# A change to a kernel

A Trainium2 kernel in raw Bass. Each change is traced through the code before it is run; then its result is given, and at the end why.

## The inputs

From the reference program:

~~~python
kernel_name = 'mk_gps_d2_gnn_r16_a26f34'
~~~

The reference program's inputs, by name, type and shape:

~~~text
x: float32 [3125, 256]
src: int32 [100000]
dst: int32 [100000]
edge_weight: float32 [100000]
L0_gnn_W_self: float32 [256, 256]
L0_gnn_W_neighbor: float32 [256, 256]
L0_gnn_bias: float32 [256]
L0_mix_W_qkv: float32 [256, 768]
L0_mix_b_qkv: float32 [768]
L0_mix_W_out: float32 [256, 256]
L0_mix_b_out: float32 [256]
L0_ffn_W1: float32 [256, 1024]
L0_ffn_b1: float32 [1024]
L0_ffn_Wg: float32 [1024, 8]
L0_ffn_bg: float32 [8]
L0_ffn_Wd: float32 [8, 1024, 256]
L0_ffn_bd: float32 [8, 256]
L1_gnn_weight: float32 [256, 256]
L1_gnn_bias: float32 [256]
L1_mix_Wq: float32 [256, 256]
L1_mix_bq: float32 [256]
L1_mix_Wk: float32 [256, 256]
L1_mix_bk: float32 [256]
L1_mix_Wv: float32 [256, 256]
L1_mix_bv: float32 [256]
L1_mix_Wo: float32 [256, 256]
L1_mix_bo: float32 [256]
L1_mix_W1: float32 [256, 1024]
L1_mix_b1: float32 [1024]
L1_mix_W2: float32 [1024, 256]
L1_mix_b2: float32 [256]
L1_mix_ln1_g: float32 [256]
L1_mix_ln1_b: float32 [256]
L1_mix_ln2_g: float32 [256]
L1_mix_ln2_b: float32 [256]
L1_ffn_Wg: float32 [256, 8]
L1_ffn_bg: float32 [8]
L1_ffn_W1: float32 [8, 256, 512]
L1_ffn_b1: float32 [8, 512]
L1_ffn_W2: float32 [8, 512, 256]
L1_ffn_b2: float32 [8, 256]
~~~

## The kernel

This version passes the check below. Parts that the changes do not touch are left out, as marked.

~~~python
import math
from contextlib import ExitStack
import concourse.bass as bass
from concourse import mybir
F32 = mybir.dt.float32
BF16 = mybir.dt.bfloat16
I32 = mybir.dt.int32
ALU = mybir.AluOpType
ACT = mybir.ActivationFunctionType
AX = mybir.AxisListType
N, E, D = 3125, 100000, 256
B = 125
NB = N // B
KC = D // 128
ET = 128
# ... lines 16 to 26 stand in the diff
FF = 1024
JF = FF // 128
# ... lines 29 to 31 left out
NS = NB // G
HALVES = ((0, 3 * B), (3 * B, G * B))
PT = 2 * B
MAXP = -(-N // PT)
CAP = N + PT
ALLP = 2 * N // PT + E0
DT = 20
AA, AB = 2, 4
# ... lines 40 to 43 left out
ds = bass.ds
def take(eng, sem, n=1):
    eng.wait_ge(sem, n)
    eng.sem_clear(sem)
class Chain:
    def __init__(self, eng, sem):
        self.eng, self.sem, self.n = eng, sem, 0
# ... lines 51 to 54 left out
    def restart(self):
        if self.n:
            self.eng.sem_clear(self.sem)
        self.n = 0
def program(nc, a, out):
    ctx = ExitStack()
    with ctx:
        def sb(name, shape, dt=F32):
            return ctx.enter_context(nc.sbuf_tensor(name, shape, dt))
        def sem(name):
            return ctx.enter_context(nc.semaphore(name))
        def pair(name):
            return [sem(name + "0"), sem(name + "1")]
        banks = [ctx.enter_context(nc.psum_tensor(f"bank{i}", [128, 512], F32)) for i in range(8)]
        ps_agg, ps_kv = banks[0], banks[7]
        ps_t, ps_h, ps_y = banks[1:3], banks[3:5], banks[5:7]
        feat0 = nc.dram_tensor("feat0", (N + 1, D), F32).ap()
        feat1 = nc.dram_tensor("feat1", (N + 1, D), F32).ap()
        rows_a = nc.dram_tensor("rows_a", (N, 2 * D), F32).ap()
        rows_b = nc.dram_tensor("rows_b", (N, 3 * D), F32).ap()
        agg_rows0 = nc.dram_tensor("agg_rows0", (N, D), F32).ap()
        agg_rows1 = nc.dram_tensor("agg_rows1", (N, D + 1), F32).ap()
        rows_x = nc.dram_tensor("rows_x", (N, D), F32).ap()
# ... lines 78 to 84 left out
        iota = sb("iota", [ET, B])
        base = sb("base", [ET, NB])
# ... lines 87 to 95 left out
        dst_f = sb("dst_f", [ET, NTP])
        w_f = sb("w_f", [ET, NTP])
        src_i = sb("src_i", [ET, NTP], I32)
        lo_tab = sb("lo_tab", [1, NB], I32)
        tail_n = sb("tail_n", [1, NB], I32)
        cum_tab = sb("cum_tab", [1, NB + 1], I32)
        cum_f = sb("cum_f", [1, NB + 1])
# ... lines 103 to 110 stand in the diff
        oh = sb("oh", [ET, CH + 1, B])
        inv_out = sb("inv_out", [B, NB])
# ... lines 113 to 152 left out
        arena = sb("arena", [128, 19020])
        def cut(at, n, parts=B):
            return arena[0:parts, at:at + n]
        row_a = cut(0, 2560).rearrange("p (i n) -> p i n", i=G)
        row_b = cut(2560, 3840).rearrange("p (i n) -> p i n", i=G)
        x1, y, f_out = (cut(n, 1280).rearrange("p (i n) -> p i n", i=G) for n in (6400, 7680, 8960))
        x_in = cut(8960, PT // B * D).rearrange("p (i n) -> p i n", i=2)
        y_out = cut(8960 + PT // B * D, PT // B * D).rearrange("p (i n) -> p i n", i=2)
        t4 = cut(10240, 2500, 128).rearrange("p (k n) -> p k n", k=4)
        ht = cut(12740, 5000, 128).rearrange("p (j n) -> p j n", j=8)
        ek = cut(12740, 2560).rearrange("p (i n) -> p i n", i=G)
        v1 = cut(15300, G * 258).rearrange("p (i c n) -> p i c n", i=G, c=2)
        t4f = cut(12740, 512, 128)
        bv_rows = cut(13252, 250, 128).rearrange("p (c n) -> p c n", c=2)
        sums = [(x1, y, row_a[:, :, 0:D], f_out),
                tuple(xg[0:B, G * k:G * k + G, 0:D] for k in range(4))]
        x_big = cut(0, 6400).rearrange("p (b d) -> p b d", b=NB)
# ... lines 170 to 172 left out
        kvf = cut(17740, 512, 128)
# ... lines 174 to 183 left out
        def scratch(rows, at, n):
            return xg[0:rows, at:at + n, :].rearrange("p a b -> p (a b)")
        e_i32 = [scratch(TR, 4 * i, 4)[:, 0:TC * ET].bitcast(I32) for i in range(2)]
# ... lines 187 to 197 stand in the diff
            sem(n) for n in ("x_loaded", "edges_loaded", "w_mix0_loaded", "w_hid0_loaded", "w_layer1_loaded",
                             "w_c_loaded", "biases_c_loaded", "b1_loaded"))
        const_full, edge_f_full, edge_ps_full, edge_ps_free = (
            sem(n) for n in ("consts_made", "edges_as_float", "edge_turn_full", "edge_turn_free"))
# ... lines 202 to 210 stand in the diff
            sem(n) for n in ("gather_buffer_clear", "w_prep", "w_prep_ps", "w_prep2", "setup_done"))
# ... lines 212 to 221 stand in the diff
        h_act, h_dve, h_free = pair("hidden_ps_full"), pair("proj_ps_full"), pair("hidden_ps_free")
        y_dve, y_free = pair("y_ps_full"), pair("y_ps_free")
# ... lines 224 to 250 left out
        dve_s, act_s = sem("vector_steps"), sem("scalar_steps")
# ... lines 252 to 266 left out
        block = ctx.enter_context(nc.Block())
        @block.sync
        def _(sp):
# ... lines 270 to 272 left out
            def sorted_rows(layer):
                sp.wait_ge(routes_full, layer + 1)
                for e in range(E0):
                    tail = sp.value_load(tail_tab[0:1, e:e + 1], min_val=CAP * e, max_val=CAP * e + N)
                    sp.dma_start(sorted_in[ds(tail, PT), :].rearrange("(i p) d -> p i d", p=B),
                                 zeros[:, :].unsqueeze(1).to_broadcast([B, PT // B, D])).then_inc(tails_stored, 16)
# ... lines 279 to 291 left out
            sp.wait_ge(edge_pad, 1)
            for e_r, n in zip(e_rows, ("dst", "src", "edge_weight")):
                sp.dma_start(e_r[TRF:TRF + 1, :], a[n][TRF * row_n:(TRF + 1) * row_n].unsqueeze(0)).then_inc(l_edge, 16)
                sp.dma_start(e_r[TRF + 1:TR, 0:E - (TRF + 1) * row_n],
                             a[n][(TRF + 1) * row_n:E].unsqueeze(0)).then_inc(l_edge, 16)
# ... lines 297 to 321 left out
            sp.dma_start(lo_tab[:, :], block_lo.rearrange("b o -> o b")).then_inc(blk_loaded, 16)
            sp.dma_start(tail_n[:, :], block_n.rearrange("b o -> o b")).then_inc(blk_loaded, 16)
# ... lines 324 to 342 left out
            for g in range(ALLP // 3):
                sp.dma_start(ov[g], zeros[:, :].unsqueeze(1).to_broadcast([B, 6, D])).then_inc(out_filled, 16)
# ... lines 345 to 420 left out
        def _(pool):
# ... lines 422 to 424 left out
            pool.memset(e_i32[1][TRF:TR, rest], NO_SRC)
            chain(pool.memset(e_f32[2][TRF:TR, rest], 0.0))
            pool.sem_inc(edge_pad, 1)
# ... lines 428 to 432 left out
            pool.iota(next_col[:, :], [[1, 1]], base=1, channel_multiplier=1, allow_small_or_imprecise_dtypes=True)
            pool.iota(region[:, :], [[CAP, E0]], base=0, channel_multiplier=0, allow_small_or_imprecise_dtypes=True)
            pool.iota(pair_at[:, :], [[PT, MAXP]], base=0, channel_multiplier=0, allow_small_or_imprecise_dtypes=True)
            chain(pool.affine_select(out=ident[:, :], in_=ident[:, :], compare_op=ALU.not_equal, fill=1.0,
                                     base=0, pattern=[[-1, 128]], channel_multiplier=1))
            pool.iota(iota[:, :], [[1, B]], base=0, channel_multiplier=0, allow_small_or_imprecise_dtypes=True)
            pool.iota(base[:, :], [[B, NB]], base=0, channel_multiplier=0, allow_small_or_imprecise_dtypes=True)
            chain(pool.iota(base_col[:, :], [[1, 1]], base=0, channel_multiplier=B, allow_small_or_imprecise_dtypes=True))
            pool.memset(dst_f[:, NT:], float(NO_DST))
            pool.memset(w_f[:, NT:], 0.0)
            chain(pool.memset(src_i[:, NT:], NO_SRC))
            chain.restart()
            pool.sem_inc(const_full, 1)
            pool.dma_start(sorted_in[0:1, :], zeros[0:1, :]).then_inc(scattered, 16)
            for f in (feat0, feat1):
                pool.dma_start(f[N:N + 1, :], zeros[0:1, :]).then_inc(pads_stored, 16)
            take(pool, scratch_free)
            pool.iota(t_iot, [[1, NT]], base=0, channel_multiplier=0,
# ... lines 451 to 453 left out
            chain.restart()
# ... lines 455 to 485 stand in the diff
                full = w_full[e % 2]
# ... lines 487 to 493 left out
            def scatter(n, src):
                take(pool, pos_full)
                for k in range(n):
                    for i in range(G):
                        pool.indirect_dma_start(
                            sorted_in, bass.IndirectOffsetOnAxis(ap=pos_cur[:, k, i:i + 1], axis=0),
                            src[:, i, :], None).then_inc(scattered, 16)
            def collect(s, j, dsts):
                take(pool, got_used[j])
                n = len(dsts)
                chain(pool.tensor_copy(pos_get[j][:, 0:n, :], pos_tab[:, 0:n, ds(s * G, G)]))
                chain.restart()
                for k, dst in enumerate(dsts):
                    for i in range(G):
# ... lines 508 to 514 stand in the diff
                expert_w(0, e)
            for b in range(AA * NS, NB):
                gather(0, b, feat0)
                if b >= AA * NS + AB and (b - AA * NS) % AB == 0:
# ... lines 519 to 529 left out
            with pool.Fori(1, NS) as s:
# ... lines 531 to 545 left out
            with pool.Fori(0, NS // 2) as p:
# ... lines 547 to 549 left out
        @block.tensor
        def _(pe):
            def mm(o, w, r, first, last, check=True):
                return pe.matmul(o, w, r, start=first, stop=last, skip_group_check=not check)
            def zero(ps, cols, start, stop):
                return mm(ps[:, 0:cols], zero_w[:, :], zero_r[:, 0:cols], start, stop, False)
            def turn(ps, at, src, n=B):
                return pe.transpose(ps[:, at:at + n], src, ident[0:n, 0:n])
            def turn_rows(*srcs):
                for i in range(G):
                    take(pe, t_free[i % 2])
# ... lines 561 to 567 left out
                    pe.sem_clear(t_full)
# ... lines 569 to 575 stand in the diff
                if g >= 2:
                    pe.wait_ge(edge_ps_free, g - 1)
                ps = ps_h[g % 2]
                for c in range(4):
                    last = pe.transpose(ps[0:ET, TR * c:TR * c + TR],
                                        e_f32[g // 2][:, ET * (4 * (g % 2) + c):ET * (4 * (g % 2) + c + 1)],
# ... lines 582 to 590 left out
            for r in range(KC):
                for c in range(KC):
                    mm(ps_y[1][:, D * r:D * r + D], t4f[:, 128 * (KC * r + c):128 * (KC * r + c) + 128],
                       wo[:, c, :], c == 0, c == KC - 1)
            for c in range(KC):
                last = mm(ps_t[0][0:B, 0:D], bv_rows[:, c, :], wo[:, c, :], c == 0, c == KC - 1)
            last.then_inc(w_prep_ps, 1)
            take(pe, setup_done)
            def aggregate(b, cols, layer, before):
                first = pe.value_load(cum_tab[0:1, ds(b, 1)], min_val=0, max_val=MAXT * NB)
                n = pe.value_load(tail_n[0:1, ds(b, 1)], min_val=1, max_val=MAXT)
                landed = (b + layer * NB + 1) * (16 * GS)
                landed = landed if isinstance(landed, int) else pe.snap(landed)
                take(pe, agg_free)
                for k in range(GR):
                    take(pe, oh_full[k])
# ... lines 607 to 627 stand in the diff
                    for half, (lo, hi) in enumerate(HALVES):
                        take(pe, h_free[half])
                        for c in range(KC):
                            last = mm(ps_h[half][:, 0:hi - lo], w[:, c, 128 * j:128 * j + 128], t4[:, c, lo:hi],
                                      c == 0, c == KC - 1)
                        last.then_inc(h_act[half], 1)
            def gates(lhs, n):
                take(pe, t_free[0])
                for i in range(G):
                    for j in range(n):
                        last = mm(ps_t[0][0:B, 8 * i:8 * i + 8], lhs(j, i), wg[:, j, :], j == 0, j == n - 1)
                last.then_inc(ps_full, 1)
            def ranks():
                take(pe, v_full)
                take(pe, t_free[0])
                for i in range(G):
                    o = ps_t[0][0:B, E0 * i:E0 * i + E0]
                    mm(o, upper[:, :], gate[:, i, :], True, i == 0)
                    for j in range(i):
                        mm(o, ones[0:B, :], gate[:, j, :], False, j == i - 1)
                for i in range(G):
                    last = mm(ps_t[0][0:B, E0 * G:E0 * G + E0], ones[0:B, :], gate[:, i, :], i == 0, i == G - 1)
                last.then_inc(ps_full, 1)
            def experts(layer, w1, w2, n):
                def turn_pair():
                    take(pe, xin_full, 16)
                    take(pe, t_free[0])
# ... lines 655 to 711 left out
            zero(ps_kv, 512, False, True).then_inc(sums_full, 1)
# ... lines 713 to 779 left out
            zero(ps_kv, NB, False, True).then_inc(deg_ps_full, 1)
# ... lines 781 to 784 left out
            zero(ps_kv, 258, False, True).then_inc(sums_full, 1)
# ... lines 786 to 853 left out
        def _(act):
            chain = Chain(act, act_s)
            def copy_turned(n):
                for i in range(G):
# ... lines 858 to 860 left out
                    act.sem_inc(t_free[i % 2], 1)
# ... lines 862 to 869 left out
            def units(slot, n, b, func):
                for j in range(n):
                    for half, (lo, hi) in enumerate(HALVES):
                        take(act, h_act[half])
                        last = act.activation(ht[:, slot + j, lo:hi], ps_h[half][:, 0:hi - lo], func, bias=b(j))
                        if j < n - 1 or half == 0:
                            last.then_inc(h_free[half], 1)
                chain(last)
                act.sem_inc(h_free[1], 1)
                act.sem_inc(ht_full[slot // 4], 1)
                chain.restart()
            def keep_aggregate(b, ap):
                cols = ap.shape[1]
# ... lines 883 to 885 left out
                act.sem_inc(agg_free, 1)
                act.dma_start(ap[ds(b * B, B), :], agg_t[:, 0:cols]).then_inc(aggt_free, 16)
# ... lines 888 to 892 left out
            def experts(layer, n, b):
                def copy_pair():
# ... lines 895 to 898 left out
                    act.sem_inc(t_free[0], 1)
# ... lines 900 to 904 left out
                for e in range(E0):
                    trips = act.value_load(pair_tab[0:1, e:e + 1], min_val=1, max_val=MAXP)
                    first = act.value_load(before_tab[0:1, e:e + 1], min_val=e, max_val=ALLP - E0 + e)
                    with act.Fori(0, trips) as t:
                        for j in range(n):
                            take(act, h_act[j % 2])
                            last = act.activation(ht[:, j, 0:PT], ps_h[j % 2][:, 0:PT], ACT.Gelu, bias=b(e, j))
                            if j < n - 1:
                                last.then_inc(h_free[j % 2], 1)
                        chain(last)
                        act.sem_inc(ht_full[0], 1)
                        act.sem_inc(h_free[(n - 1) % 2], 1)
                        copy_pair()
                        take(act, yout_full)
                        pair = nc.s_assert_within(act.snap(first + t), 0, ALLP - 1,
                                                  skip_runtime_bounds_check_because="ALLP pairs hold all rows")
# ... lines 921 to 1022 left out
        def _(dve):
            chain = Chain(dve, dve_s)
            ts, tt, stt = dve.tensor_scalar, dve.tensor_tensor, dve.scalar_tensor_tensor
# ... lines 1026 to 1114 left out
            chain.restart()
# ... lines 1116 to 1118 left out
            chain(dve.tensor_copy(n_f[:, :], tail_n[:, :]))
            chain(dve.tensor_tensor_scan(cum_f[:, 1:NB + 1], ones[0:1, 0:NB], n_f[:, :], 0.0, ALU.mult, ALU.add))
# ... lines 1121 to 1126 left out
            chain(ts(st4, st4, 1.0 / D, None, ALU.mult))
            chain(tt(wq4, wq4, st4.unsqueeze(3).to_broadcast([128, KC, 2, D]), ALU.subtract))
            bq2 = bias0[:, 0:512].rearrange("p (h n) -> p h n", h=2)
            chain(dve.tensor_reduce(st[:, 0, 0:2], bq2, AX.X, ALU.add))
            chain(ts(st[:, 0, 0:2], st[:, 0, 0:2], 1.0 / D, None, ALU.mult))
            chain(tt(bq2, bq2, st[:, 0, 0:2].unsqueeze(2).to_broadcast([B, 2, D]), ALU.subtract))
            take(dve, w_prep_ps)
            for c in range(KC):
                ts(bv_rows[:, c, :], ones[:, :], b1_col[:, c:c + 1], None, ALU.mult)
# ... lines 1136 to 1142 left out
            chain.restart()
            chain(dve.memset(st2[:, :], 0.0))
# ... lines 1145 to 1183 stand in the diff
                chain(dve.tensor_reduce(st[:, 1, :], src, AX.X, ALU.max))
                chain(tt(mask, src, wide(st[:, 1, :]), ALU.is_ge))
                chain(stt(out=mask, in0=mask, scalar=-8.0, in1=iota[0:B, 0:8].unsqueeze(1).to_broadcast([B, G, 8]),
# ... lines 1187 to 1196 stand in the diff
                    take(dve, y_dve[i % 2])
                    if i == 0:
# ... lines 1199 to 1201 left out
                    if i < G - 1:
                        last.then_inc(y_free[i % 2], 1)
                chain(last)
# ... lines 1205 to 1211 stand in the diff
                chain(tt(st[:, 8, :], st[:, 6, :], st[:, 3, :], ALU.mult))
                chain(ts(st[:, 9, :], st[:, 8, :], 1e-12, None, ALU.max))
                chain(dve.reciprocal(st[:, 10, :], st[:, 9, :]))
                chain(tt(st[:, 11, :], st[:, 10, :], st[:, 6, :], ALU.mult))
                for i in range(G):
                    last = ts(ek[:, i, 0:D], row_b[:, i, D:2 * D], st[:, 7, i:i + 1], None, ALU.mult)
# ... lines 1218 to 1220 left out
                for i in range(G):
                    last = ts(row_a[:, i, D:2 * D], row_b[:, i, 0:D], st[:, 11, i:i + 1], None, ALU.mult)
                chain(last)
                dve.sem_inc(rowa_full, 1)
                take(dve, ps_full)
                chain(tt(st2[:, 0:2], st2[:, 0:2], ps_t[0][:, 0:2], ALU.add))
# ... lines 1227 to 1234 stand in the diff
            chain(ts(st2[:, 0:2], st2[:, 0:2], 1e-12, None, ALU.max))
            chain(dve.reciprocal(st2[:, 0:2], st2[:, 0:2]))
            for c in range(KC):
                last = ts(kvf[:, D * c:D * c + D], ps_kv[:, D * c:D * c + D], st2[:, c:c + 1], 1.0 / math.sqrt(N),
                          ALU.mult, ALU.mult)
# ... lines 1240 to 1243 left out
            dve.sem_inc(y_free[0], 1)
# ... lines 1245 to 1247 left out
            dve.sem_inc(y_free[1], 1)
# ... lines 1249 to 1252 left out
            big = 12582912.0
            chain(dve.tensor_copy(src_lo, src_i[:, 0:ND]))
# ... lines 1255 to 1269 stand in the diff
                pr = ps_t[0][0:B, 0:E0 * G].rearrange("p (i e) -> p i e", i=G)
                chain(tt(lg[:, :, :], pr, cnt[:, :].unsqueeze(1).to_broadcast([B, G, E0]), ALU.add))
                chain(tt(cnt[:, :], cnt[:, :], ps_t[0][0:B, E0 * G:E0 * G + E0], ALU.add))
                dve.sem_inc(t_free[0], 1)
                for k, mask in enumerate(masks):
                    chain(tt(mask, mask, lg[:, :, :], ALU.mult))
# ... lines 1276 to 1278 left out
                chain(dve.tensor_copy(pos_f[:, 0:n, ds(s * G, G)], st[:, 4:4 + n, :]))
                dve.sem_inc(pos_full, 1)
            def routes(n):
                chain(dve.tensor_copy(tail_tab[:, :], cnt[0:1, :]))
                chain(tt(count[:, :], cnt[:, :], region[:, :], ALU.subtract))
                chain(ts(count[:, :], count[:, :], -1.0, None, ALU.add))
                chain(tt(pair_msk[:, :, :], count[:, :].unsqueeze(2).to_broadcast([B, E0, MAXP]),
                         pair_at[:, :].unsqueeze(1).to_broadcast([B, E0, MAXP]), ALU.is_ge))
                chain(dve.tensor_reduce(pairs_f[:, :], pair_msk[:, :, :], AX.X, ALU.add))
                chain(ts(pairs_f[:, :], pairs_f[:, :], 1.0, None, ALU.max))
                chain(dve.tensor_copy(pair_tab[:, :], pairs_f[0:1, :]))
                chain(dve.memset(before_f[:, :], 0.0))
                chain(dve.tensor_tensor_scan(before_f[:, 1:E0 + 1], ones[0:B, 0:E0], pairs_f[:, :], 0.0,
                                             ALU.mult, ALU.add))
# ... lines 1293 to 1295 left out
                chain(ts(shift[:, 1:E0], pairs_f[:, 0:E0 - 1], float(PT), -float(CAP), ALU.mult, ALU.add))
                for e in range(1, E0):
                    chain(ts(pos_up[:, 0:n, :], pos_f[:, 0:n, :], region[:, e:e + 1], None, ALU.is_ge))
                    chain(ts(pos_up[:, 0:n, :], pos_up[:, 0:n, :], shift[:, e:e + 1], None, ALU.mult))
# ... lines 1300 to 1304 left out
            def experts(layer):
                for e in range(E0):
                    trips = dve.value_load(pair_tab[0:1, e:e + 1], min_val=1, max_val=MAXP)
                    dve.wait_ge(w_full[e % 2], loads(layer, e))
                    chain.restart()
                    with dve.Fori(0, trips):
                        take(dve, yout_free, 16)
                        for i in range(2):
                            take(dve, y_dve[i])
                            last = tt(y_out[:, i, :], ps_y[i][0:B, 0:D], be[:, e % 2, :], ALU.add)
                            if i == 0:
                                last.then_inc(y_free[0], 1)
                        chain(last)
                        dve.sem_inc(y_free[1], 1)
                        dve.sem_inc(yout_full, 1)
                        chain.restart()
                    dve.sem_inc(w_free[e % 2], 1)
                take(dve, yout_free, 16)
                dve.sem_inc(yout_free, 16)
                dve.sem_inc(sorted_done, 1)
# ... lines 1325 to 1340 stand in the diff
                take(dve, rowx_free, 16)
                each(lambda i: tt(x1[:, i, :], ps_y[i % 2][0:B, 0:D], row_a[:, i, 0:D], ALU.add), y_dve, y_free)
# ... lines 1343 to 1358 stand in the diff
                dve.sem_inc(t_free[0], 1)
                chain(dve.tensor_reduce(st[:, 1, :], lg[:, :, :], AX.X, ALU.max))
                chain(tt(lt[:, :, :], lg[:, :, :], wide(st[:, 1, :]), ALU.subtract))
# ... lines 1362 to 1365 left out
                chain(tt(lt[:, :, :], lt[:, :, :], wide(st[:, 3, :]), ALU.mult))
                first_max(lt[:, :, :], gate[:, :, :])
                dve.sem_inc(v_full, 1)
                chain(tt(lu[:, :, :], lt[:, :, :], gate[:, :, :], ALU.mult))
                chain(dve.tensor_reduce(st[:, 0, :], lu[:, :, :], AX.X, ALU.add))
                chain(dve.tensor_copy(p_tab[:, ds(s * G, G)], st[:, 0, :]))
                chain(dve.tensor_copy(lu[:, :, :], gate[:, :, :]))
# ... lines 1373 to 1379 stand in the diff
                if not isinstance(s, int):
                    landed = dve.snap(landed)
                take(dve, rowx_in, 16)
                take(dve, rowb_free, 16)
                chain(dve.tensor_copy(p_cur[:, :], p_tab[:, ds(s * G, G)]))
                dve.wait_ge(got[0], landed)
                for i in range(G):
                    last = stt(out=row_b[:, i, 0:D], in0=y[:, i, :], scalar=p_cur[:, i:i + 1], in1=x1[:, i, :],
                               op0=ALU.mult, op1=ALU.add)
# ... lines 1389 to 1396 left out
            def messages1(s):
                take(dve, fout_ok)
                iv = inv_out[:, ds(s * G, G)].unsqueeze(2).to_broadcast([B, G, D])
                chain(tt(f_out, row_b[:, :, D:2 * D], iv, ALU.mult))
                dve.sem_inc(fout_full, 1)
            def project1(s, more):
                take(dve, k4_used)
                dve.memset(v1[:, :, :, 128:129], 1.0)
                for i in range(G):
                    take(dve, h_dve[i % 2])
                    tt(row_a[:, i, :], ps_h[i % 2][0:B, :], bias1[:, 0:512], ALU.add).then_inc(h_free[i % 2], 1)
# ... lines 1408 to 1410 left out
                    if i < G - 1:
                        last.then_inc(y_free[i % 2], 1)
                chain(last)
                dve.sem_inc(y_free[0], 1)
                for n in (1, 0):
                    chain(ts(ek[:, :, D * n:D * n + D], row_a[:, :, D * n:D * n + D], 0.0, None, ALU.min))
                    dve.sem_inc(act_in2[n], 1)
                if more:
# ... lines 1419 to 1423 left out
                if more:
# ... lines 1425 to 1428 left out
                          op0=ALU.max, op1=ALU.add))
                dve.sem_inc(q_full, 1)
# ... lines 1431 to 1437 stand in the diff
            layer0(NS - 1, 0)
            take(dve, deg_ps_full)
            chain(ts(inv_out[:, :], ps_kv[0:B, 0:NB], 1.0, None, ALU.max))
# ... lines 1441 to 1448 left out
            chain.restart()
            with dve.Fori(0, NS - 1) as s:
# ... lines 1451 to 1463 left out
            for h in range(4):
                p = slice(DH * h, DH * h + DH)
                kv = ps_kv[p, 0:258].rearrange("p (c n) -> p c n", c=KC)
                dve.tensor_copy(kvd[p, :, DH * h:DH * h + DH], kv[:, :, DH * h:DH * h + DH])
                last = dve.tensor_copy(kvd[p, :, 128 + h:129 + h], kv[:, :, 128:129])
            chain(last)
            chain.restart()
# ... lines 1471 to 1484 stand in the diff
                    take(dve, h_dve[i % 2])
                    num = ps_h[i % 2][0:B, 0:264].rearrange("p (c n) -> p c n", c=KC)
                    chain(ts(lt[:, i, :].rearrange("p (c h) -> p c h", c=KC), num[:, :, 128:132], 1e-6, None, ALU.add))
                    chain(dve.reciprocal(lt[:, i, :], lt[:, i, :]))
                    for c in range(KC):
                        last = tt(y[:, i, 128 * c:128 * c + 128].rearrange("p (h n) -> p h n", h=4),
                                  num[:, c, 0:128].rearrange("p (h n) -> p h n", h=4),
                                  lt[:, i, 4 * c:4 * c + 4].unsqueeze(2).to_broadcast([B, 4, DH]), ALU.mult)
                    if i < G - 1:
                        last.then_inc(h_free[i % 2], 1)
# ... lines 1495 to 1520 stand in the diff
                chain(dve.reciprocal(rs[:, :], sd[:, :]))
                for i in range(G):
                    last = ts(agg_s[:, i, 0:D], agg_s[:, i, 0:D], rs[:, i:i + 1], None, ALU.mult)
                chain(last)
                dve.sem_inc(v_full, 1)
                each(lambda i: tt(row_a[:, i, 0:D], ps_y[i % 2][0:B, 0:D], bc[:, 0, :], ALU.add), y_dve, y_free)
                landed = s * (32 * G) + 16 * (NB + 1)
# ... lines 1528 to 1536 stand in the diff
                chain(stt(out=f_out, in0=row_a[:, :, 0:D], scalar=-1.0, in1=f_out, op0=ALU.add, op1=ALU.add))
                dve.sem_inc(fout_full, 1)
# ... lines 1539 to 1547 stand in the diff
                dve.sem_inc(t_free[0], 1)
                first_max(lg[:, :, :], lt[:, :, :])
                chain(stt(out=lg[:, :, :], in0=lt[:, :, :], scalar=-3.0e38, in1=lg[:, :, :], op0=ALU.mult, op1=ALU.add))
                first_max(lg[:, :, :], lu[:, :, :])
# ... lines 1552 to 1561 stand in the diff
            with dve.Fori(0, NS - 2) as p:
# ... lines 1563 to 1570 left out
            def sum_step(p, j, first, last):
# ... lines 1572 to 1576 left out
                dve.wait_ge(got[j], landed if isinstance(p, int) else dve.snap(landed))
# ... lines 1578 to 1582 left out
                chain.restart()
            for j in range(2):
                sum_step(0, j, True, False)
            with dve.Fori(1, NS // 2) as p:
# ... lines 1587 to 1589 left out
_NAMES = """x src dst edge_weight L0_gnn_W_self L0_gnn_W_neighbor L0_gnn_bias L0_mix_W_qkv L0_mix_b_qkv
# ... lines 1591 to 1608 left out
~~~

## The check

Each version is built for the chip and then run in the instruction-level simulator with its race detector on. The run must end, and the outputs must be finite and agree with the reference within bounds. A version can fail by a data race, a semaphore race, a deadlock, NaN or inf, wrong values, a read of memory that it has not written, or a refusal by the build. The simulator fills memory that was never written with NaN and refuses most reads of bytes that still belong to an earlier tile.

## Change 1, to the kernel above

~~~diff
--- before.py
+++ after.py
@@ -16,11 +16,11 @@
 TR, TC = 98, 8
 NT = TR * TC
 TRF = 96
+NO_DST, NO_SRC = 8192, N
 GS, GR = 8, 4
 CH = GS * GR
 NTP = NT + CH + 4
 MAXT = NT - CH + 1
-NO_DST, NO_SRC = 8192, N
 H0, E0 = 1024, 8
 H1, E1 = 512, 8
 J0, J1 = H0 // 128, H1 // 128
@@ -103,8 +103,9 @@
         n_f = sb("n_f", [1, NB])
         idx_cur = [sb(f"idx_cur{j}", [ET, CH], I32) for j in range(2)]
         idx_tail = sb("idx_tail", [ET, 1], I32)
-        dst_cur = sb("dst_cur", [ET, CH])
-        w_cur = sb("w_cur", [ET, CH])
+        dst_cur = [sb(f"dst_cur{j}", [ET, CH]) for j in range(2)]
+        w_cur = [sb(f"w_cur{j}", [ET, CH]) for j in range(2)]
+        iota_cur = [sb(f"iota_cur{j}", [ET, B]) for j in range(3)]
         dst_tail = sb("dst_tail", [ET, 1])
         w_tail = sb("w_tail", [ET, 1])
         xg = sb("xg", [ET, CH + 1, D + 1])
@@ -187,11 +188,13 @@
         e_f32 = [scratch(TR, 8 + 4 * i, 4)[:, 0:TC * ET] for i in range(3)]
         e_rows = (e_i32[0], e_i32[1], e_f32[2])
         ND = 40 * DT
-        src_hi, src_lo = cut(8960, ND, ET), cut(2560, ND, ET)
+        dig_lo, dig_hi = (cut(2560 + i * (ND // 2), ND // 2, ET).bitcast(BF16) for i in range(2))
         oh_lo = [cut(2560 + ND + i * (DT * B // 2), DT * B // 2, ET).bitcast(BF16)
-                 .rearrange("p (t l) -> p t l", t=DT) for i in range(2)]
+                 .rearrange("p (l t) -> p l t", t=DT) for i in range(2)]
         oh_hi = [cut(18300 + i * (DT * NB // 2), DT * NB // 2, ET).bitcast(BF16)
-                 .rearrange("p (t l) -> p t l", t=DT) for i in range(2)]
+                 .rearrange("p (l t) -> p l t", t=DT) for i in range(2)]
+        iota_t = cut(8960, DT * B // 2, ET).bitcast(BF16).rearrange("p (l t) -> p l t", t=DT)
+        src_lo, src_hi = cut(2560 + ND, ND, ET), cut(2560 + 2 * ND, ND, ET)
         range_t = scratch(NB, 0, 16)
         t_min, t_max, t_msk, t_val, t_iot = (range_t[:, NT * i:NT * i + NT] for i in range(5))
         l_x, l_edge, l_w0, l_wh, l_l1, l_c, l_bc, l_b1 = (
@@ -202,9 +205,9 @@
         minmax_full, minmax_stored, minmax_loaded, tile_iota, scratch_free, tabs_full = (
             sem(n) for n in ("tile_range_made", "tile_range_stored", "tile_range_loaded", "tile_numbers_made",
                              "edge_rows_free", "edge_tables_made"))
+        edge_pad, pads_stored = sem("edge_rows_padded"), sem("pad_rows_stored")
         blk_full, blk_stored, blk_loaded, tabs_ready = (
             sem(n) for n in ("block_range_made", "block_range_stored", "block_range_loaded", "block_tables_ready"))
-        edge_pad, pads_stored = sem("edge_rows_padded"), sem("pad_rows_stored")
         feat0_full, feat0_stored = sem("feat0_made"), sem("feat0_stored")
         deg_full, deg_free, deg_ps_full = pair("degree_onehot_full"), pair("degree_onehot_free"), sem("degree_counted")
         xg_clear, w_prep, w_prep_ps, w_prep2, setup_done = (
@@ -212,10 +215,9 @@
         xg_full = [sem(f"rows_full{k}") for k in range(GR)]
         xg_free = [sem(f"rows_free{k}") for k in range(GR)]
         oh_full = [sem(f"onehot_full{k}") for k in range(GR)]
-        oh_free = [sem(f"onehot_free{k}") for k in range(GR)]
         idx_full, tail_idx = sem("indices_full"), sem("tail_index_full")
         tail_full, tail_free = sem("tail_rows_full"), sem("tail_rows_free")
-        tail_oh_full, tail_oh_free = sem("tail_onehot_full"), sem("tail_onehot_free")
+        tail_oh_full = sem("tail_onehot_full")
         pool_s = sem("pool_steps")
         agg_full, agg_free = sem("agg_ps_full"), sem("agg_ps_free")
         t_act, t_free = pair("turned_ps_full"), pair("turned_ps_free")
@@ -455,31 +457,45 @@
             pool.wait_ge(feat0_stored, 80)
             pool.wait_ge(blk_loaded, 32)
             pool.wait_ge(pads_stored, 32)
-            def indices(g):
-                lo = pool.value_load(lo_tab[0:1, g % NB:g % NB + 1], min_val=0, max_val=NT - 1)
-                pool.tensor_copy(idx_cur[g % 2][:, :], src_i[:, ds(lo, CH)]).then_inc(idx_full, 1)
+            def tables(g):
+                j, b = g % 2, g % NB
+                lo = pool.value_load(lo_tab[0:1, b:b + 1], min_val=0, max_val=NT - 1)
+                pool.tensor_copy(idx_cur[j][:, :], src_i[:, ds(lo, CH)]).then_inc(idx_full, 1)
+                pool.tensor_copy(dst_cur[j][:, :], dst_f[:, ds(lo, CH)]).then_inc(idx_full, 1)
+                pool.tensor_copy(w_cur[j][:, :], w_f[:, ds(lo, CH)]).then_inc(idx_full, 1)
+                pool.tensor_scalar(iota_cur[g % 3][:, :], iota[:, :], float(B * b), None, ALU.add).then_inc(idx_full, 1)
+            def onehot(g, s, dst, w):
+                if g < NB:
+                    return pool.tensor_scalar(oh[:, s, :], iota_cur[g % 3][:, :], dst, w, ALU.is_equal, ALU.mult)
+                return pool.tensor_scalar(oh[:, s, :], iota_cur[g % 3][:, :], dst, None, ALU.is_equal)
             def gather(layer, b, feat):
                 g = layer * NB + b
+                j = g % 2
                 lo = pool.value_load(lo_tab[0:1, b:b + 1], min_val=0, max_val=NT - 1)
                 n = pool.value_load(tail_n[0:1, b:b + 1], min_val=1, max_val=MAXT)
-                take(pool, idx_full)
+                take(pool, idx_full, 4)
                 for k in range(GR):
                     take(pool, xg_free[k])
                     if k == GR - 1 and g + 1 < 2 * NB:
-                        indices(g + 1)
+                        tables(g + 1)
                     for s in range(GS * k, GS * k + GS):
                         pool.indirect_dma_start(
                             xg[:, s, 0:D], None, feat,
-                            bass.IndirectOffsetOnAxis(ap=idx_cur[g % 2][:, s:s + 1], axis=0)).then_inc(xg_full[k], 16)
+                            bass.IndirectOffsetOnAxis(ap=idx_cur[j][:, s:s + 1], axis=0)).then_inc(xg_full[k], 16)
+                        last = onehot(g, s, dst_cur[j][:, s:s + 1], w_cur[j][:, s:s + 1])
+                    last.then_inc(oh_full[k], 1)
                 with pool.Fori(0, n) as c:
                     at = nc.s_assert_within(pool.snap(lo + c + CH), 0, NTP - 1,
                                             skip_runtime_bounds_check_because="a block's last tile lies inside the table")
                     take(pool, tail_free)
                     pool.tensor_copy(idx_tail[:, :], src_i[:, ds(at, 1)]).then_inc(tail_idx, 1)
-                    take(pool, tail_idx)
+                    pool.tensor_copy(dst_tail[:, :], dst_f[:, ds(at, 1)]).then_inc(tail_idx, 1)
+                    pool.tensor_copy(w_tail[:, :], w_f[:, ds(at, 1)]).then_inc(tail_idx, 1)
+                    take(pool, tail_idx, 3)
                     pool.indirect_dma_start(
                         xg[:, CH, 0:D], None, feat,
                         bass.IndirectOffsetOnAxis(ap=idx_tail[:, 0:1], axis=0)).then_inc(tail_full, 16)
+                    onehot(g, CH, dst_tail[:, 0:1], w_tail[:, 0:1]).then_inc(tail_oh_full, 1)
             def expert_w(layer, e):
                 if layer or e >= 2:
                     take(pool, w_free[e % 2])
@@ -508,7 +524,7 @@
                         pool.indirect_dma_start(
                             dst[:, i, :], None, sorted_out,
                             bass.IndirectOffsetOnAxis(ap=pos_get[j][:, k, i:i + 1], axis=0)).then_inc(got[j], 16)
-            indices(0)
+            tables(0)
             for b in range(AA * NS):
                 gather(0, b, feat0)
             for e in range(2):
@@ -569,7 +585,7 @@
             def at(k, i):
                 return t4[:, k, B * i:B * i + B]
             pe.wait_ge(const_full, 1)
-            for s in xg_free + oh_free + [tail_free, tail_oh_free, agg_free] + t_free + h_free + y_free:
+            for s in xg_free + [tail_free, agg_free] + t_free + h_free + y_free:
                 pe.sem_inc(s, 1)
             take(pe, edge_f_full)
             for g in range(6):
@@ -607,21 +623,17 @@
                     pe.wait_ge(xg_full[k], landed)
                     for s in range(GS * k, GS * k + GS):
                         last = mm(ps_agg[0:B, 0:cols], oh[:, s, :], xg[:, s, 0:cols], s == 0, False, False)
-                        if k and s == GS * k:
-                            last.then_inc(oh_free[k - 1], 1)
                     last.then_inc(xg_free[k], 1)
                 with pe.Fori(0, n) as c:
                     take(pe, tail_oh_full)
                     pe.wait_ge(tail_full, pe.snap((before + first + c + 1) * 16))
                     mm(ps_agg[0:B, 0:cols], oh[:, CH, :], xg[:, CH, 0:cols], False, False, False).then_inc(tail_free, 1)
-                    zero(ps_agg, cols, False, False).then_inc(tail_oh_free, 1)
-                zero(ps_agg, cols, False, False).then_inc(oh_free[GR - 1], 1)
                 zero(ps_agg, cols, False, True).then_inc(agg_full, 1)
             def degrees():
                 for j in range(2):
                     take(pe, deg_full[j])
                     for t in range(DT):
-                        last = mm(ps_kv[0:B, 0:NB], oh_lo[j][:, t, :], oh_hi[j][:, t, :], False, False, False)
+                        last = mm(ps_kv[0:B, 0:NB], oh_lo[j][:, :, t], oh_hi[j][:, :, t], False, False, False)
                     last.then_inc(deg_free[j], 1)
             def hidden(w):
                 for j in range(w.shape[2] // 128):
@@ -1145,39 +1157,6 @@
             dve.sem_inc(setup_done, 1)
             dve.sem_inc(xa_used, 1)
             chain.restart()
-            def onehots(b, weighted):
-                lo = dve.value_load(lo_tab[0:1, ds(b, 1)], min_val=0, max_val=NT - 1)
-                chain.restart()
-                if weighted:
-                    dve.tensor_copy(w_cur[:, :], w_f[:, ds(lo, CH)])
-                chain(ts(dst_cur[:, :], dst_f[:, ds(lo, CH)], base[:, ds(b, 1)], None, ALU.subtract))
-                for k in range(GR):
-                    take(dve, oh_free[k])
-                    for s in range(GS * k, GS * k + GS):
-                        if weighted:
-                            last = ts(oh[:, s, :], iota[:, :], dst_cur[:, s:s + 1], w_cur[:, s:s + 1],
-                                      ALU.is_equal, ALU.mult)
-                        else:
-                            last = ts(oh[:, s, :], iota[:, :], dst_cur[:, s:s + 1], None, ALU.is_equal)
-                    last.then_inc(oh_full[k], 1)
-                chain.restart()
-            def tails(b, weighted):
-                lo = dve.value_load(lo_tab[0:1, ds(b, 1)], min_val=0, max_val=NT - 1)
-                n = dve.value_load(tail_n[0:1, ds(b, 1)], min_val=1, max_val=MAXT)
-                chain.restart()
-                with dve.Fori(0, n) as c:
-                    at = nc.s_assert_within(dve.snap(lo + c + CH), 0, NTP - 1,
-                                            skip_runtime_bounds_check_because="a block's last tile lies inside the table")
-                    take(dve, tail_oh_free)
-                    if weighted:
-                        dve.tensor_copy(w_tail[:, :], w_f[:, ds(at, 1)])
-                    chain(ts(dst_tail[:, :], dst_f[:, ds(at, 1)], base[:, ds(b, 1)], None, ALU.subtract))
-                    if weighted:
-                        ts(oh[:, CH, :], iota[:, :], dst_tail[:, 0:1], w_tail[:, 0:1],
-                           ALU.is_equal, ALU.mult).then_inc(tail_oh_full, 1)
-                    else:
-                        ts(oh[:, CH, :], iota[:, :], dst_tail[:, 0:1], None, ALU.is_equal).then_inc(tail_oh_full, 1)
-                    chain.restart()
             def wide(t):
                 return t.unsqueeze(2).to_broadcast([B, G, 8])
             def first_max(src, mask):
@@ -1187,10 +1166,10 @@
                           op0=ALU.mult, op1=ALU.add))
                 chain(dve.tensor_reduce(st[:, 2, :], mask, AX.X, ALU.min))
                 chain(tt(mask, mask, wide(st[:, 2, :]), ALU.is_equal))
+            chain.restart()
             with dve.Fori(0, NS) as s:
                 take(dve, xa_in, 32)
                 dve.sem_inc(v_full, 1)
-                onehots(s * AA, True)
                 for i in range(G):
                     take(dve, h_dve[i % 2])
                     tt(row_b[:, i, 0:512], ps_h[i % 2][0:B, :], bias0[:, 0:512], ALU.add).then_inc(h_free[i % 2], 1)
@@ -1205,7 +1184,6 @@
                 dve.sem_inc(y_free[0], 1)
                 dve.sem_inc(act_in, 1)
                 chain(tt(row_a[:, :, 0:D], row_a[:, :, 0:D], x1, ALU.add))
-                tails(s * AA, True)
                 take(dve, act_out)
                 chain(ts(st[:, 4:6, :], st[:, 0:2, :], 1e-7, None, ALU.add))
                 chain(dve.reciprocal(st[:, 6:8, :], st[:, 4:6, :]))
@@ -1227,8 +1205,7 @@
                 dve.sem_inc(t_free[0], 1)
                 take(dve, k4_used)
                 dve.sem_inc(xa_used, 1)
-                onehots(s * AA + 1, True)
-                tails(s * AA + 1, True)
+                chain.restart()
             take(dve, sums_full)
             dve.sem_inc(loop_a_done, 1)
             root()
@@ -1255,15 +1232,18 @@
             chain(ts(src_hi, src_lo, 1.0 / B, 0.004 - 0.5, ALU.mult, ALU.add))
             chain(ts(src_hi, src_hi, big, -big, ALU.add, ALU.add))
             chain(stt(out=src_lo, in0=src_hi, scalar=-float(B), in1=src_lo, op0=ALU.mult, op1=ALU.add))
+            dve.tensor_copy(dig_hi, src_hi)
+            dve.tensor_copy(dig_lo, src_lo)
+            chain(dve.tensor_copy(iota_t, iota[:, :].unsqueeze(2).to_broadcast([ET, B, DT])))
             for j in range(2):
                 dve.sem_inc(deg_free[j], 1)
             chain.restart()
             def degrees(t0):
                 for j in range(2):
                     take(dve, deg_free[j])
-                    for o, dig, n in ((oh_lo[j], src_lo, B), (oh_hi[j], src_hi, NB)):
-                        last = tt(o, iota[:, 0:n].unsqueeze(1).to_broadcast([ET, DT, n]),
-                                  dig[:, ds(t0 + j * DT, DT)].unsqueeze(2).to_broadcast([ET, DT, n]), ALU.is_equal)
+                    for o, dig, n in ((oh_lo[j], dig_lo, B), (oh_hi[j], dig_hi, NB)):
+                        last = tt(o, iota_t[:, 0:n, :],
+                                  dig[:, ds(t0 + j * DT, DT)].unsqueeze(1).to_broadcast([ET, n, DT]), ALU.is_equal)
                     last.then_inc(deg_full[j], 1)
             def positions(s, masks):
                 take(dve, ps_full)
@@ -1325,16 +1305,9 @@
                 dve.sem_inc(got_used[0], 1)
                 dve.sem_inc(rowx_used, 1)
             def layer0(s, more):
-                def hots(i):
-                    if 0 < i < more or i == AB == more:
-                        onehots(s * AB + AA * NS + i, True)
-                    if 0 < i < more:
-                        tails(s * AB + AA * NS + i, True)
                 def degs(i):
                     if more:
                         degrees(s * (10 * DT) + i * (2 * DT))
-                if more:
-                    tails(s * AB + AA * NS, True)
                 degs(0)
                 take(dve, rowa_in, 32)
                 dve.sem_inc(v_full, 1)
@@ -1343,16 +1316,13 @@
                 dve.sem_inc(rowx_full, 1)
                 if not isinstance(s, int) or s < NS - 1:
                     dve.sem_inc(rowa_used, 1)
-                hots(1)
                 degs(1)
                 landed = s * (16 * G) + 16
                 dve.wait_ge(scattered, landed if isinstance(s, int) else dve.snap(landed))
                 dve.tensor_copy(p_cur[:, 0:1], ones[0:B, 0:1])
                 norm(y, x1)
                 dve.sem_inc(v_full, 1)
-                hots(2)
                 degs(2)
-                hots(3)
                 take(dve, ps_full)
                 pg = ps_t[0][0:B, 0:8 * G].rearrange("p (i e) -> p i e", i=G)
                 chain(tt(lg[:, :, :], pg, bg_bc[:, :].unsqueeze(1).to_broadcast([B, G, 8]), ALU.add))
@@ -1373,7 +1343,6 @@
                 degs(3)
                 positions(s, (lu[:, :, :],))
                 degs(4)
-                hots(4)
                 chain.restart()
             def result0(s):
                 landed = (s + 1) * (16 * G)
@@ -1431,7 +1400,6 @@
                 if more:
                     messages1(s + 1)
                 chain.restart()
-            onehots(AA * NS, True)
             with dve.Fori(0, NS - 2) as s:
                 layer0(s, AB)
             layer0(NS - 2, AB - 1)
@@ -1471,14 +1439,6 @@
             dve.wait_ge(l_c, 16 * 7)
             dve.wait_ge(l_bc, 16 * 7)
             def mixer(b, stages):
-                def hots(i):
-                    if i in stages[1:]:
-                        onehots(b + stages.index(i), False)
-                    if i in stages:
-                        tails(b + stages.index(i), False)
-                    if i == stages[-1] + 1:
-                        onehots(b + len(stages), False)
-                hots(0)
                 take(dve, rowb_in, 16)
                 dve.sem_inc(v_full, 1)
                 for i in range(G):
@@ -1495,26 +1455,19 @@
                 chain(last)
                 dve.sem_inc(h_free[0], 1)
                 dve.sem_inc(v_full, 1)
-                hots(1)
                 take(dve, rowx_free, 16)
                 each(lambda i: tt(x1[:, i, :], ps_y[i % 2][0:B, 0:D], row_b[:, i, D:2 * D], ALU.add), y_dve, y_free)
                 chain(tt(x1, x1, across(bc[:, 1, :]), ALU.add))
-                hots(2)
                 norm(x1, x1, bc[:, 3, :], bc[:, 4, :])
                 dve.sem_inc(v_full, 1)
-                hots(3)
                 each(lambda i: tt(y[:, i, :], ps_y[i % 2][0:B, 0:D], x1[:, i, :], ALU.add), y_dve, y_free)
                 chain(tt(y, y, across(bc[:, 2, :]), ALU.add))
-                hots(4)
                 norm(y, y, bc[:, 5, :], bc[:, 6, :])
                 chain(tt(x1, y, row_b[:, :, 0:D], ALU.add))
                 dve.sem_inc(rowx_full, 1)
                 dve.sem_inc(rowb_used, 1)
-                hots(5)
                 chain.restart()
             def graph(s, b, n):
-                if n:
-                    tails(b, False)
                 take(dve, aggs_in, 32)
                 chain(ts(sd[:, :], agg_s[:, :, D], 1.0, None, ALU.max))
                 root()
@@ -1528,9 +1481,6 @@
                 dve.wait_ge(scattered, landed if isinstance(s, int) else dve.snap(landed))
                 chain(ts(row_a[:, :, D:2 * D], row_a[:, :, 0:D], 0.0, None, ALU.min))
                 dve.sem_inc(act_in, 1)
-                if n > 1:
-                    onehots(b + 1, False)
-                    tails(b + 1, False)
                 take(dve, act_out)
                 chain(stt(out=row_a[:, :, 0:D], in0=row_a[:, :, 0:D], scalar=0.0, in1=row_a[:, :, D:2 * D],
                           op0=ALU.max, op1=ALU.add))
@@ -1539,9 +1489,6 @@
                 norm(row_a[:, :, D:2 * D], f_out)
                 dve.sem_inc(v_full, 1)
                 dve.sem_inc(rowx_used, 1)
-                if n > 2:
-                    onehots(b + 2, False)
-                    tails(b + 2, False)
                 take(dve, ps_full)
                 pg = ps_t[0][0:B, 0:8 * G].rearrange("p (i e) -> p i e", i=G)
                 chain(tt(lg[:, :, :], pg, bg_bc[:, :].unsqueeze(1).to_broadcast([B, G, 8]), ALU.add))
@@ -1552,10 +1499,7 @@
                 chain(tt(gate[:, :, :], lt[:, :, :], lu[:, :, :], ALU.add))
                 dve.sem_inc(v_full, 1)
                 positions(s, (lt[:, :, :], lu[:, :, :]))
-                if n and not isinstance(b, int):
-                    onehots(b + n, False)
                 chain.restart()
-            onehots(0, False)
             dve.sem_inc(rowx_used, 1)
             with dve.Fori(0, 2) as s:
                 mixer(s * len(FOUR), FOUR)
~~~

### Trace

1. Hunks in order.
- `NO_DST, NO_SRC` moves up, values unchanged.
- `dst_cur` and `w_cur` become pairs; `iota_cur` adds three [128,125] fp32 tiles. Growth is 128+128+1500 bytes per partition.
- Degree scratch: new bf16 `dig_lo`, `dig_hi` and `iota_t`; `src_lo` and `src_hi` move; `oh_lo` and `oh_hi` become (l t).
- `edge_pad` and `pads_stored` are declared earlier; `oh_free` and `tail_oh_free` go.
- Pool: `indices` becomes `tables`; `onehot` is added; `idx_full` counts 4 and `tail_idx` counts 3.
- PE: initial increments, `oh_free` increments and two `zero` calls go; `degrees` slices `[:, :, t]`.
- DVE: `onehots`, `tails` and every `hots` go; `chain.restart()` is added twice around loop A's body; the degree setup and compares use bf16.

2. Values. The old form compared `iota` with `dst - base[b]`; the new one compares `iota + 125*b` with `dst`. For b=0, 12 and 24 the ranges are 0..124, 1500..1624 and 3000..3124, all exact in fp32. `NO_DST` 8192 matches none. `g < NB` selects weighting in layer 0 (g 0..24); layer 1 (g 25..49) has none, as `weighted=False` had. `b` is a Python integer in the static `lo_tab[0:1, b:b + 1]`, so `float(B * b)` builds.

3. Are the Pool operands legal? `pool.tensor_scalar` takes SBUF fp32 with [128,1] fp32 pointer scalars and writes SBUF. No PSUM is touched.

4. Read after write on Pool. `tables(0)` gives four `idx_full` increments; `gather(0)` has `take(pool, idx_full, 4)`. At k=3 `tables(1)` gives four more, after that clear, and `gather(1)` takes them. At g=49 the guard `g + 1 < 2 * NB` stops it. Every trip is exactly 4. The tail has three copies and `take(pool, tail_idx, 3)` before the DMA and the `onehot`. `iota` is Pool's own, chained earlier.

5. Does `tables(g+1)` overwrite `dst_cur[(g+1)%2]` while block g-1 reads it? The overwrite follows `take(pool, xg_free[3])` in gather g. That token comes from PE's k=3 matmul of g-1, which followed `take(pe, oh_full[k])` for all k and `wait_ge(xg_full[k], landed)`. Thus the one-hots and the DMAs reading `idx_cur` are complete. g=0 uses the initial token; g=1 overwrites slot 0 after block 0.

6. `iota_cur` is read by tails too, and the token of step 5 is posted before the tails of g-1. With two slots that would clash. With three, `tables(g+1)` overwrites slot (g+1)%3, last used by g-2. PE took the `tail_oh_full` of g-2's last trip before beginning g-1, so the g-1 token orders it. For g=2, slot 0 is rewritten after block 0's tails; for g=24 and 25 the running g keeps the rotation unbroken.

7. Is `oh` free? The removed `oh_free[k-1]` rode on a later matmul, and the last one on a `zero`. Now Pool writes `oh[:, s, :]` after `xg_free[k]`, carried by the last matmul of group k. That matmul reads both `oh` and `xg`; the Trainium skill's page "TensorE: Matmul & The Clock Gate" states that MATMULs complete in program order, and a matmul needs its stationary operand loaded. Groups of eight are covered. For a tail, `mm(... oh[:, CH, :], xg[:, CH, ...]).then_inc(tail_free, 1)` covers `oh` CH, `xg` CH, `dst_tail`, `w_tail` and `idx_tail`, since PE waited for `tail_oh_full` and `tail_full` first.

8. Semaphore counts. Pool cannot post `oh_full[k]` twice before PE clears it, because each post needs an `xg_free[k]` token issued after that clear. `tail_oh_full` alternates with `tail_free` the same way. PE seeds one of each in `xg_free + [tail_free, agg_free]`. The removed `zero` calls added zero to open sums; the closing `zero(... False, True)` still posts `agg_full`.

9. Deadlock? PE already needed Pool's gathers at the same point; now `oh_full[k]` comes from that same Pool loop, behind the same token. DVE drops out. No new edge reaches backward.

10. Are `dst_f` and `w_f` written before Pool reads them? Pool pads columns NT onward itself; the body copies and their signal are left out. Pool does wait for `feat0_stored` 80 and `blk_loaded` 32 before `tables(0)`, and already read `src_i` there. PE turns the third table (weights) after `src`, so the `w_f` ordering is not fully visible and stays a residual risk.

11. Degree layout. `dig_lo` is 2560..2960, `dig_hi` 2960..3360, `oh_lo` 3360..4610 and 4610..5860, `src_lo` 3360..4160, `src_hi` 4160..4960. `src_*` lie under `oh_lo`, but are read only before `chain(dve.tensor_copy(iota_t, ...))`, and `degrees` comes later on DVE. Whether that last wait also covers the two earlier unchained copies: the Trainium skill's PSUM page calls the VectorE queue strict FIFO, so they finish no later than the chained one. The old span 2560..5860 is not exceeded, though `src_*` now touch 3360..4960 at setup rather than at the first compare; the waits just before (1249 to 1252) are left out.

12. `iota_t` covers 8960..10210, where `src_hi` covered 8960..9760. Its end stays below `t4` at 10240. It must survive layer 0. The visible layer 0 writes include `x1` (6400..7680) and `y` (7680..8960), in `norm(y, x1)`. `f_out` shares the start of the old `src_hi` range; a whole write of it there would have destroyed old digits too. `x_in` and `y_out` end at 9984 and follow the routes.

13. Digit values: low 0..124, high 0..25, exact in bf16. High digit 25 (`NO_SRC` 3125) matches no column of 0..24. `oh_lo` is [128,125,20] and `oh_hi` [128,25,20]; `[:, :, t]` gives 125 stationary and 25 moving columns at step 20, which is legal and only slower. The last call starts at 600+160+20=780 and ends at 800=ND. Offsets are multiples of 20 bf16 elements, so aligned.

14. Chain state. Removed blocks held restarts. Loop A now enters with n=0 and ends with `chain.restart()`. `layer0`, `mixer` and `graph` already end with a restart; the degree setup and the `kvd` block restart before their loops. Do removed waits leave a bare read after write? The projection ends in `chain(last)`, the mixer's row loop ends in `chain(last)`, and `dve.tensor_copy(p_cur...)` is followed by `norm`, not by a removed wait.

15. Weighing. No certain fault appears. The riskiest new access is the rewrite of `iota_cur` under earlier tails, closed by `iota_cur[g % 3]` with `take(pool, xg_free[k])`. Residual risks are Pool's first read of `w_f`, the region past 9760, and a space total that cannot be formed. The forecast is that the version will pass.

Verdict before the run: it passes the check (chance of passing: 83 in 100).

### Result

The version passed the check.

## Why change 1 passed

A near version failed with a data race:

~~~text
RaceCondition: Single-core race (core 0)
READ(arena) without proper synchronization with prior op WRITE(arena) which is DVE instruction #172, but this READ is only synchronized with DVE instructions through #169.
Prior Instruction I-19848 : DVE TensorTensor out=[dt.float32@arena_set+1536:[[19020, 125], [1, 256]]] in=[dt.float32@bank6_set+256:[[512, 125], [1, 256]], dt.float32@bias_set+768:[[1792, 125], [1, 256]]] op=AluOpType.add  update:S[y_ps_free1]++1
[cut]
~~~

From that version to this one:

~~~diff
--- before.py
+++ after.py
@@ -1167,4 +1167,5 @@
                 chain(dve.tensor_reduce(st[:, 2, :], mask, AX.X, ALU.min))
                 chain(tt(mask, mask, wide(st[:, 2, :]), ALU.is_equal))
+            chain.restart()
             with dve.Fori(0, NS) as s:
                 take(dve, xa_in, 32)
@@ -1205,4 +1206,5 @@
                 take(dve, k4_used)
                 dve.sem_inc(xa_used, 1)
+                chain.restart()
             take(dve, sums_full)
             dve.sem_inc(loop_a_done, 1)
~~~

The easiest place to break was a removal. The deleted `onehots` and `tails` also ran `chain.restart()` inside DVE's `with dve.Fori(0, NS) as s:`. `restart` clears `vector_steps` and sets `self.n` to 0. The body of `Chain.__call__` is left out; its use implies one increment per call and a wait for the running count, fixed when the loop is built. Without a clear in the loop, the first trip is right, but the second begins with the semaphore already at the first trip's final count, so its waits pass at once.

The near version shows this. DVE #172 writes `row_a[:, 3, 0:D]` (arena+1536 = 3*512) from `bank6_set` with `y_ps_free1`, and the flagged read is synchronized only through #169. The read is not named; likely it is `chain(tt(row_a[:, :, 0:D], row_a[:, :, 0:D], x1, ALU.add))`, whose only guard is the preceding `chain(last)`.

The `chain.restart()` after `dve.sem_inc(xa_used, 1)` at the body's end makes every trip start from zero. The deciding rule comes from the code: a chain inside a runtime loop must return to zero each trip. The message reports a missing order, and the two-line repair ties it to the missing restart. The Trainium skill likewise says VectorE's DRAIN does not make a same-engine read after write safe.

On a chip. No chip run of this version is shown, and a pass in the simulator leaves that open.

The trace in hindsight. The forecast was right. Step 14 decided it: "Loop A now enters with n=0 and ends with `chain.restart()`", though it did not spell out that later trips' waits would otherwise be stale, and step 15 ranked `iota_cur` as riskier. Recounted: three `iota_cur` tiles add 1500 bytes, `iota_t` spans 8960..10210, and the last degree call spans 780..800. Steps 10, 11 and 12 leaned on left-out lines: the writer of `w_f`, the waits before `src_*` touch 3360..4960, and the users of the region past 9760. Step 11 also inferred completion order from a FIFO queue. The pass settles these doubts, and the open space total, for the build and simulator only.

To carry over. When helper calls are deleted from a runtime loop, list the counter resets they carried as well as their waits. Check on the second trip that each cumulative wait whose count is fixed when the loop is built still starts from a cleared semaphore.
